# A change to a kernel

A Trainium2 kernel in raw Bass. Each change is traced through the code before it is run; then its result is given, and at the end why.

## The inputs

The reference program's inputs, by name, type and shape:

~~~text
L0_attn_x: float32 [8, 512, 128]
L0_attn_ln1_g: float32 [128]
L0_attn_ln1_b: float32 [128]
L0_attn_Wq: float32 [128, 1024]
L0_attn_Wk: float32 [128, 1024]
L0_attn_Wv: float32 [128, 1024]
L0_attn_Wo: float32 [1024, 128]
L0_attn_ln2_g: float32 [128]
L0_attn_ln2_b: float32 [128]
L0_attn_Wf1: float32 [128, 512]
L0_attn_Wf2: float32 [512, 128]
L0_ffn_gate_w: float32 [128, 8]
L0_ffn_gate_b: float32 [8]
L0_ffn_w1: float32 [8, 128, 512]
L0_ffn_b1: float32 [8, 512]
L0_ffn_w2: float32 [8, 512, 128]
L0_ffn_b2: float32 [8, 128]
~~~

## The kernel

This version passes the check below. Parts that the changes do not touch are left out, as marked.

~~~python
from contextlib import ExitStack
import concourse.bass as bass
from concourse import mybir
F32 = mybir.dt.float32
F32R = mybir.dt.float32r
BF16 = mybir.dt.bfloat16
U32 = mybir.dt.uint32
I32 = mybir.dt.int32
ALU = mybir.AluOpType
ACT = mybir.ActivationFunctionType
AX = mybir.AxisListType
P = 128
B, T, D = 8, 512, 128
CH = T // P
H, DH = 16, 64
PAIRS = H // 2
DV1 = DH + 1
NF = 4
F = NF * P
E = 8
TOKENS = B * T
# ... lines 22 to 34 left out
def build(nc, x_d, ln1_g, ln1_b, wq_d, wk_d, wv_d, wo_d, ln2_g, ln2_b, wf1_d, wf2_d,
# ... lines 36 to 39 left out
    with ExitStack() as ctx:
# ... lines 41 to 47 left out
        wo = [sb(f"wo_{k}", [P, PAIRS * D], F32R) for k in ("hi", "lo")]
# ... lines 49 to 57 left out
        before = sb("before", [P, P], BF16)
# ... lines 59 to 64 left out
        v_aug = sb("v_aug", [P, CH * H * DV1])
        va = v_aug[:, :].rearrange("p (c h j) -> p c h j", c=CH, h=H)
        hT = [[sb(f"hT{n}_{k}", [P, T], F32R) for k in ("hi", "lo")] for n in range(2)]
        h2T = [sb(f"h2T_{k}", [P, T], F32R) for k in ("hi", "lo")]
        gT = [sb(f"gT_{k}", [P, NF, T], F32R) for k in ("hi", "lo")]
        oT = [sb(f"oT_{k}", [P, T], F32R) for k in ("hi", "lo")]
        state = sb("state", [P, CH - 1, 2 * DV1])
# ... lines 72 to 84 left out
        ktok = chunks(take(T))
# ... lines 86 to 90 left out
        h32 = take(T)
# ... lines 92 to 104 left out
        x3_all = take(B * T)
        xc = x3_all.rearrange("p (b c d) -> p b c d", b=B, c=CH)
# ... lines 107 to 116 left out
        den = sb("den", [P, 4])
# ... lines 118 to 147 left out
        bank = [ctx.enter_context(nc.psum_tensor(f"bank{n}", [P, 512], F32)) for n in range(8)]
        bkA, bkB, bkC, bkE, bkF, bkG, bkH, bkY = bank
# ... lines 150 to 153 left out
        q_mm, k_mm, v_mm, sc_mm, kt_mm, u_mm, o_mm, ot_mm, wo_mm = (
            sem(n) for n in ("q_mm", "k_mm", "v_mm", "sc_mm", "kt_mm", "u_mm", "o_mm", "ot_mm", "wo_mm"))
        q_relu, q_exp, k_relu, k_exp, v_sb, kt_sb, ot_hi, yT_sb = (
            sem(n) for n in ("q_relu", "q_exp", "k_relu", "k_exp", "v_sb", "kt_sb", "ot_hi", "yT_sb"))
        q_phi, k_phi, a_msk, s_part, s_sb, o_den, o_sb, ot_lo = (
            sem(n) for n in ("q_phi", "k_phi", "a_msk", "s_part", "s_sb", "o_den", "o_sb", "ot_lo"))
# ... lines 160 to 163 left out
        h32_sb, h_hi, h_lo, x1_sb, xx_sb, h232_sb, h2_hi, h2_lo, gelu_sb, g_hi, g_lo = (
            sem(n) for n in ("h32_sb", "h_hi", "h_lo", "x1_sb", "xx_sb", "h232_sb", "h2_hi", "h2_lo", "gelu_sb",
                             "g_hi", "g_lo"))
        y2_sb, s3_sb, x3T_sb, lg_sb, lg_st, ex_sb, tp, rk, rt_sb, dup_sb, x3_st, sct = (
            sem(n) for n in ("y2_sb", "s3_sb", "x3T_sb", "lg_sb", "lg_st", "ex_sb", "tp", "rk", "rt_sb", "dup_sb",
# ... lines 169 to 190 left out
        def _(sp):
# ... lines 192 to 197 left out
            sp.dma_start(v_aug[:, 3072:4096].rearrange("p (t n) -> p t n", t=PAIRS),
                         wo_d.rearrange("(t p) n -> p t n", p=P)).then_inc(ld_w, 16)
            sp.dma_start(stage[:, 0, :], wf1_d).then_inc(ld_stage[0], 16)
            sp.dma_start(stage[:, 1, :].rearrange("p (t n) -> p t n", t=NF),
# ... lines 202 to 209 left out
            sp.dma_start(w2[:, :].rearrange("p (e t n) -> p e t n", e=E, t=NF),
# ... lines 211 to 217 left out
            def sequence(b, first, last):
                if not last:
# ... lines 220 to 224 left out
                if not first and not last:
# ... lines 226 to 231 left out
            with sp.Fori(1, B - 1) as b:
                sequence(b, False, False)
            sequence(B - 1, False, True)
# ... lines 235 to 237 left out
            store_x3(B - 2)
            store_x3(B - 1)
# ... lines 240 to 245 left out
            sp.wait_ge(sct, 16 * 2 * CH * B)
# ... lines 247 to 255 left out
            sp.wait_ge(x3_st, 16 * B)
# ... lines 257 to 275 left out
            with sp.Fori(2, B - 1, 2) as i:
# ... lines 277 to 279 left out
            store_group(B - 2, 0)
            store_group(B - 1, 1)
            for n in range(2):
                sp.wait_ge(out_st[n], 16 * (B // 2))
        @block.tensor
        def _(pe):
            def split3(out, w, wcols, m, mcols, first=True, last=True):
                pe.matmul(out, w[0][:, wcols], m[0][:, mcols], start=first, stop=False)
                pe.matmul(out, w[1][:, wcols], m[0][:, mcols], start=False, stop=False)
                return pe.matmul(out, w[0][:, wcols], m[1][:, mcols], start=False, stop=last)
            def blk(c, n=P):
                return slice(c * n, (c + 1) * n)
            ALLT = slice(0, T)
            def turn(out, src):
                for c in range(CH):
                    mm = pe.transpose(out[:, blk(c)], src(c), ident[:, :])
                return mm
            def q_proj(par, p):
                split3(bkA[:, :], wq, blk(p), hT[par], ALLT).then_inc(q_mm, 1)
            def k_proj(par, p):
                split3(bkB[:, :], wk, blk(p), hT[par], ALLT).then_inc(k_mm, 1)
            def v_proj(par, half, c):
                h, out = hT[par], bkC[:, :]
                pe.matmul(out, h[0][:, blk(c)], wv[0][:, blk(half, 512)], start=True, stop=False)
                pe.matmul(out, h[1][:, blk(c)], wv[0][:, blk(half, 512)], start=False, stop=False)
                pe.matmul(out, h[0][:, blk(c)], wv[1][:, blk(half, 512)], start=False, stop=True).then_inc(v_mm, 1)
            def front_t(b):
                pe.wait_ge(ln_x[0], b + 1)
                turn(bkE, lambda c: xln[:, c, :]).then_inc(f1_mm, 1)
            def otr():
                turn(bkC, lambda c: on[:, c, :]).then_inc(ot_mm, 1)
            def wo_acc(p):
                split3(bkY[:, :], wo, blk(p), oT, ALLT, first=(p == 0), last=(p == PAIRS - 1)).then_inc(wo_mm, 1)
            def y_t(b, out):
                pe.wait_ge(yT_sb, b + 1)
                turn(out, lambda c: colT[:, blk(c)]).then_inc(yt_mm, 1)
# ... lines 316 to 318 left out
            def ffn1(b, f, out):
                if f == 0:
                    pe.wait_ge(h2_lo, b + 1)
                split3(out[:, :], wf1, blk(f), h2T, ALLT).then_inc(ff1_mm, 1)
            def ffn2(b, out):
                for f in range(NF):
                    pe.wait_ge(g_lo, b * NF + f + 1)
                    g = [gT[0][:, f, :], gT[1][:, f, :]]
                    mm = split3(out[:, :], wf2, blk(f), g, ALLT, first=(f == 0), last=(f == NF - 1))
                mm.then_inc(ff2_mm, 1)
            def y2_t(b, out):
                pe.wait_ge(y2_sb, b + 1)
                turn(out, lambda c: colT[:, blk(c)]).then_inc(y2_mm, 1)
            def x3_t(b, out):
                pe.wait_ge(ln_x[2], b + 1)
                turn(out, lambda c: routed[:, c, 0, 0:D]).then_inc(x3_mm, 1)
            def gate(b, out):
                pe.wait_ge(x3T_sb, b + 1)
                for c in range(CH):
                    mm = pe.matmul(out[:, blk(c, E)], colT[:, blk(c)], gw[:, :], start=True, stop=True)
                mm.then_inc(gate_mm, 1)
            def ranks(b, out):
                pe.wait_ge(tp, (b + 1) * TP_STEPS)
                flat = chosen[:, :, :].rearrange("p c e -> p (c e)")
                pe.matmul(out[:, 0:CH * E], before[:, :], flat, start=True, stop=True)
# ... lines 344 to 381 stand in the diff
                    for h in range(2):
                        hs = slice(h * DH, (h + 1) * DH)
# ... lines 384 to 405 stand in the diff
                        pe.matmul(out[:, 0:2 * DV1], qT[cur][:, blk(c)], state[:, c - 1, :], start=True, stop=False)
                    for h in range(2):
                        mm = pe.matmul(out[:, blk(h, DV1)], am[h][:, c, :], va[:, c, 2 * p + h, :],
# ... lines 409 to 440 stand in the diff
            pe.wait_ge(cst, CST_ALL)
            front_t(0)
            pe.wait_ge(h_lo, 1)
            pe.wait_ge(wlo, 4)
            q_proj(0, 0)
            k_proj(0, 0)
            for c in range(CH):
                if c > 0:
                    pe.wait_ge(v_sb, c)
                v_proj(0, 0, c)
            sequence(0, 0, True, False)
            with pe.Fori(1, B - 2, 2) as b:
                sequence(b, 1, False, False)
                sequence(b + 1, 0, False, False)
            sequence(B - 1, 1, False, True)
            b = B - 1
            pe.wait_ge(o_sb, 2 * B * PAIRS)
            otr()
            pe.wait_ge(ot_lo, B * PAIRS)
            wo_acc(PAIRS - 1)
            y_t(b, bkF)
            h2_t(b, bkE)
            ffn1(b, 0, bkA)
            ffn1(b, 1, bkB)
            ffn1(b, 2, bkG)
            ffn1(b, 3, bkH)
            ffn2(b, bkC)
            y2_t(b, bkY)
            x3_t(b, bkA)
            gate(b, bkB)
            ranks(b, bkG)
# ... lines 472 to 474 left out
            X, L, M, Y = bank[0:2], bank[2:4], bank[4:6], bank[6:8]
# ... lines 476 to 492 left out
            def hidden_t(t, n, reuse):
# ... lines 494 to 496 left out
                for f in range(NF):
                    mm = pe.transpose(M[n % 2][:, blk(f)], hb[n % 2][:, blk(f)], ident[:, :])
                mm.then_inc(ht_mm, 1)
            def layer2(t, n, e, reuse):
# ... lines 501 to 503 left out
                for f in range(NF):
                    mm = pe.matmul(Y[n % 2][:, 0:D], hTe[n % 2][:, blk(f)], w2[:, bass.ds(e * F + f * D, D)],
                                   start=(f == 0), stop=(f == NF - 1))
                mm.then_inc(l2_mm, 1)
# ... lines 508 to 525 left out
        def _(act):
            def copy(out, src):
                return act.activation(out, src, ACT.Copy)
            def y_copy(b):
                act.wait_ge(wo_mm, PAIRS * (b + 1))
                copy(colT, bkY[:, :]).then_inc(yT_sb, 1)
            def h2_copy(b):
                act.wait_ge(h232_sb, b + 1)
                copy(h2T[0][:, :], h32).then_inc(h2_hi, 1)
            def gelus(b, fs, banks):
                for f in fs:
                    if f >= 2:
                        act.wait_ge(g_lo, b * NF + f - 1)
                    act.wait_ge(ff1_mm, b * NF + f + 1)
                    act.activation(g32[f % 2], banks[f][:, :], ACT.Gelu).then_inc(gelu_sb, 1)
            def y2_copy(b, src):
                act.wait_ge(ff2_mm, b + 1)
                copy(colT, src[:, :]).then_inc(y2_sb, 1)
            def x3_copy(b, src):
                act.wait_ge(x3_mm, b + 1)
                copy(colT, src[:, :]).then_inc(x3T_sb, 1)
            def gate_exp(b):
                act.wait_ge(lg_st, 2 * (b + 1))
                act.activation(pe_[:, :, :], lg[:, :, :], ACT.Exp).then_inc(ex_sb, 1)
            def ot_high(g):
                act.wait_ge(ot_mm, g)
                copy(oT[0][:, :], bkC[:, :]).then_inc(ot_hi, 1)
            def q_exps(g):
                act.wait_ge(q_mm, g + 1)
                act.activation(e_q, bkA[:, :], ACT.Relu, scale=-1.0).then_inc(q_relu, 1)
                act.wait_ge(q_relu, g + 1)
                act.activation(e_q, e_q, ACT.Exp, scale=-1.0).then_inc(q_exp, 1)
            def k_exps(g):
                act.wait_ge(k_mm, g + 1)
                act.activation(e_k, bkB[:, :], ACT.Relu, scale=-1.0).then_inc(k_relu, 1)
                act.wait_ge(k_relu, g + 1)
                act.activation(e_k, e_k, ACT.Exp, scale=-1.0).then_inc(k_exp, 1)
            def v_copy(n, half, c):
                act.wait_ge(v_mm, n)
                copy(va[:, c, half * 8:(half + 1) * 8, 0:DH],
# ... lines 566 to 609 stand in the diff
            act.wait_ge(ld_w, 64)
            for n, w in enumerate((wq, wk, wv, wo)):
                copy(w[0][:, :], v_aug[:, n * 1024:(n + 1) * 1024]).then_inc(whi, 1)
                if n == 1:
                    act.wait_ge(h32_sb, 1)
                    copy(hT[0][0][:, :], h32).then_inc(h_hi, 1)
            for n, w in enumerate((wf1, wf2)):
                act.wait_ge(ld_stage[n], 16)
                copy(w[0][:, :], stage[:, n, :]).then_inc(whi, 1)
            q_exps(0)
            k_exps(0)
            act.wait_ge(cst_dve, 1)
            for c in range(CH):
                v_copy(c + 1, 0, c)
            sequence(0, 0, True, False)
            with act.Fori(1, B - 2, 2) as b:
                sequence(b, 1, False, False)
                sequence(b + 1, 0, False, False)
            sequence(B - 1, 1, False, True)
            b = B - 1
            ot_high(B * PAIRS)
            y_copy(b)
            h2_copy(b)
            gelus(b, range(NF), {0: bkA, 1: bkB, 2: bkG, 3: bkH})
            y2_copy(b, bkC)
            x3_copy(b, bkA)
            gate_exp(b)
            X, M = bank[0:2], bank[4:6]
            HALF = F // 2
            def rows_hi(t, n, reuse):
# ... lines 640 to 642 left out
                copy(xT[n % 2][0][:, :], X[n % 2][:, 0:P]).then_inc(xt_hi, 1)
# ... lines 644 to 673 left out
            with act.Fori(2, B - 1, 2) as i:
# ... lines 675 to 677 left out
        def _(dve):
# ... lines 679 to 702 left out
            def front_apply(b):
                ln_apply(0, lambda c: xln[:, c, :], xln, b)
            def front_scale(b, reuse):
                dve.wait_ge(f1_mm, b + 1)
                if reuse:
                    dve.wait_ge(h_lo, b)
                dve.tensor_scalar(h32, bkE[:, :], cols[:, 0:1], cols[:, 1:2], ALU.mult, ALU.add).then_inc(h32_sb, 1)
            def front_low(b, par):
                dve.wait_ge(h_hi, b + 1)
                dve.wait_ge(h32_sb, b + 1)
                low(hT[par][1][:, :], h32, hT[par][0][:, :]).then_inc(h_lo, 1)
            def residual1(b, src):
                dve.wait_ge(yt_mm, b + 1)
                dve.wait_ge(ld_xres, 16 * (b + 1))
                dve.tensor_tensor(x1, bank_chunks(src), xres, ALU.add).then_inc(x1_sb, 1)
                dve.wait_ge(x1_sb, b + 1)
                dve.tensor_tensor(xx1, x1, xres, ALU.add).then_inc(xx_sb, 1)
                ln_stats(1, x1, b)
            def norm2(b):
                dve.wait_ge(xx_sb, b + 1)
                ln_apply(1, lambda c: x1[:, c, :], x1, b)
            def scale2(b, src, fronts):
                dve.wait_ge(h2_mm, b + 1)
                dve.wait_ge(h_lo, fronts)
                dve.tensor_scalar(h32, src[:, :], cols[:, 2:3], cols[:, 3:4], ALU.mult, ALU.add).then_inc(h232_sb, 1)
            def low2(b):
                dve.wait_ge(h2_hi, b + 1)
                dve.wait_ge(h232_sb, b + 1)
                low(h2T[1][:, :], h32, h2T[0][:, :]).then_inc(h2_lo, 1)
            def split_g(b, fs):
                for f in fs:
                    dve.wait_ge(gelu_sb, b * NF + f + 1)
                    dve.tensor_copy(gT[0][:, f, :], g32[f % 2]).then_inc(g_hi, 1)
                for f in fs:
                    dve.wait_ge(g_hi, b * NF + f + 1)
                    low(gT[1][:, f, :], g32[f % 2], gT[0][:, f, :]).then_inc(g_lo, 1)
            def residual2(b, src):
                dve.wait_ge(y2_mm, b + 1)
                dve.tensor_tensor(xx1, bank_chunks(src), xx1, ALU.add).then_inc(s3_sb, 1)
                dve.wait_ge(s3_sb, b + 1)
                ln_stats(2, xx1, b)
            def norm3(b):
                ln_apply(2, lambda c: routed[:, c, 0, 0:D], xx1, b)
            def logits(b, src):
                dve.wait_ge(gate_mm, b + 1)
# ... lines 748 to 754 stand in the diff
                                  ALU.subtract).then_inc(lg_st, 1)
            def top2(b):
                apart(dve)
                dve.wait_ge(ex_sb, b + 1)
                for c in range(CH):
                    ins = dve.max(top[:, c, :], pe_[:, c, :])
                ins.then_inc(tp, 1)
                apart(dve)
                dve.wait_ge(tp, TP_STEPS * b + 1)
                for c in range(CH):
                    ins = dve.max_index(topi[:, c, :], top[:, c, :], pe_[:, c, :])
                dve.tensor_tensor(wsum[:, :], top[:, :, 0], top[:, :, 1], ALU.add).then_inc(tp, 1)
                dve.wait_ge(tp, TP_STEPS * b + 2)
                dve.reciprocal(wsum[:, :], wsum[:, :])
                for k in range(2):
                    ins = dve.tensor_tensor(onehot[:, k, :, :],
                                            topi[:, :, k:k + 1].broadcast_to([P, CH, E]),
                                            iota_e[:, :].unsqueeze(1).broadcast_to([P, CH, E]), ALU.is_equal)
                ins.then_inc(tp, 1)
                dve.wait_ge(tp, TP_STEPS * b + 3)
                dve.tensor_tensor(routed[:, :, :, D + 1], top[:, :, 0:2],
                                  wsum[:, :].unsqueeze(2).broadcast_to([P, CH, 2]), ALU.mult)
                dve.tensor_tensor(chosen[:, :, :], onehot[:, 0, :, :], onehot[:, 1, :, :], ALU.add).then_inc(tp, 1)
            def place(b, src):
                dve.wait_ge(rank_mm, b + 1)
                n = [b * RK_STEPS]
                def then(ins):
                    n[0] = n[0] + 1
                    ins.then_inc(rk, 1)
                    dve.wait_ge(rk, n[0])
                tot = src[:, CH * E:2 * CH * E].rearrange("p (c e) -> p c e", c=CH)
                then(dve.tensor_copy(base[:, 0, :], base[:, CH, :]))
                for c in range(CH):
                    then(dve.tensor_tensor(base[:, c + 1, :], tot[:, c, :], base[:, c, :], ALU.add))
                then(dve.tensor_tensor(rank[:, :, :], src[:, 0:CH * E].rearrange("p (c e) -> p c e", c=CH),
                                       base[:, 0:CH, :], ALU.add))
                for k in range(2):
                    then(dve.tensor_tensor(prod[:, k, :, :], rank[:, :, :], onehot[:, k, :, :], ALU.mult))
                then(dve.tensor_copy(routed[:, :, :, D].bitcast(U32), dest[:, :, :]))
                then(dve.tensor_scalar(dest[:, :, :], dest[:, :, :], float(2 * T), None, ALU.add))
                then(dve.tensor_reduce(slot_f[:, :, :], prod[:, :, :, :], AX.X, ALU.add))
                dve.tensor_copy(slot[:, :, :], slot_f[:, :, :]).then_inc(rt_sb, 1)
            def phi(out, pre, e):
                return dve.scalar_tensor_tensor(out=out, in0=pre[:, :], scalar=0.0, in1=e, op0=ALU.max, op1=ALU.add)
            def q_phis(g, gp):
                dve.wait_ge(q_exp, g + 1)
                phi(qT[gp], bkA, e_q).then_inc(q_phi, 1)
            def k_phis(g, gp):
                dve.wait_ge(k_exp, g + 1)
                phi(kT[gp], bkB, e_k).then_inc(k_phi, 1)
            def ot_low(g):
                dve.wait_ge(ot_hi, g)
                low(oT[1][:, :], bkC[:, :], oT[0][:, :]).then_inc(ot_lo, 1)
            def normalise(g, bk, half):
                dve.wait_ge(o_mm, 2 * g + half + 1)
                o4 = bk[:, 0:4 * DV1].rearrange("p (x j) -> p x j", x=4)
                i = 4 * g + 2 * half
                dve.tensor_scalar(den[:, :], o4[:, :, DH], EPS_DEN, None, ALU.max).then_inc(o_den, 1)
                dve.wait_ge(o_den, i + 1)
                dve.reciprocal(rden[:, :], den[:, :]).then_inc(o_den, 1)
                dve.wait_ge(o_den, i + 2)
                dve.tensor_tensor(on[:, 2 * half:2 * half + 2, :].rearrange("p c (h j) -> p (c h) j", h=2),
                                  o4[:, :, 0:DH], rden[:, :].unsqueeze(2).broadcast_to([P, 4, DH]),
                                  ALU.mult).then_inc(o_sb, 1)
            def states(g):
                dve.wait_ge(u_mm, g + 1)
                for c in range(CH - 1):
                    for h in range(2):
                        hs, js = slice(h * DH, (h + 1) * DH), slice(h * DV1, (h + 1) * DV1)
                        u = bkH[hs, 260 + c * DV1:260 + (c + 1) * DV1]
                        if c == 0:
                            ins = dve.tensor_copy(state[hs, 0, js], u)
                        else:
                            ins = dve.tensor_tensor(state[hs, c, js], u, state[hs, c - 1, js], ALU.add)
                    if c < CH - 2:
                        ins.then_inc(s_part, 1)
                        dve.wait_ge(s_part, 2 * g + c + 1)
# ... lines 832 to 891 stand in the diff
            front_scale(0, False)
            for n, w in enumerate((wq, wk)):
                dve.wait_ge(whi, n + 1)
                low(w[1][:, :], v_aug[:, n * 1024:(n + 1) * 1024], w[0][:, :]).then_inc(wlo, 1)
            front_low(0, 0)
            for n, w in ((2, wv), (3, wo)):
                dve.wait_ge(whi, n + 1)
                low(w[1][:, :], v_aug[:, n * 1024:(n + 1) * 1024], w[0][:, :]).then_inc(wlo, 1)
            dve.wait_ge(wlo, 4)
            dve.memset(va[:, :, :, DH:DV1], 1.0).then_inc(cst_dve, 1)
            for n, w in enumerate((wf1, wf2)):
                dve.wait_ge(whi, n + 5)
                low(w[1][:, :], stage[:, n, :], w[0][:, :]).then_inc(wlo, 1)
            q_phis(0, 0)
            k_phis(0, 0)
            dve.wait_ge(cst, CST_ALL)
            dve.tensor_scalar(base[:, CH, :], iota_e[:, :], float(REGION), None, ALU.mult)
            dve.tensor_copy(pads[:, :, D].bitcast(U32), padf[:, E:2 * E]).then_inc(pads_dmy, 1)
            dve.wait_ge(dmy_st, 32)
            sequence(0, 0, True, False)
            with dve.Fori(1, B - 2, 2) as b:
                sequence(b, 1, False, False)
                sequence(b + 1, 0, False, False)
            sequence(B - 1, 1, False, True)
            b = B - 1
            ot_low(B * PAIRS)
            residual1(b, bkF)
            norm2(b)
            scale2(b, bkE, B)
            low2(b)
            split_g(b, (0, 1))
            split_g(b, (2, 3))
            residual2(b, bkY)
            norm3(b)
            logits(b, bkB)
            top2(b)
            place(b, bkG)
# ... lines 929 to 953 left out
            X, L, M, Y = bank[0:2], bank[2:4], bank[4:6], bank[6:8]
# ... lines 955 to 1004 left out
                dve.wait_ge(c_r, i + 1)
                dve.scalar_tensor_tensor(out=nmr[k][:, :], in0=mv[k][:, :, 0], scalar=-1.0, in1=rs_c[k][:, :], op0=ALU.mult,
                                         op1=ALU.mult).then_inc(c_nb, 1)
            dve.wait_ge(ld_x3, 16)
            group(0, 0, False)
            group(1, 1, False)
            bias_of(0, 0)
            bias_of(1, 1)
            with dve.Fori(2, B - 1, 2) as i:
                for k in range(2):
                    group(i + k, k, True)
                for k in range(2):
                    bias_of(i + k, k)
        @block.gpsimd
        def _(pool):
            def count(v):
                return v if isinstance(v, int) else pool.snap(pool.to_reg(v))
            def rstds(k, i):
                nth = count(i + 1)
                apart(pool)
                pool.wait_ge(ln_mv[k], nth)
                pool.tensor_scalar(ve[k][:, :], mv[k][:, :, 1], EPS_LN, 1.0, ALU.add, ALU.mult).then_inc(ln_ve[k], 1)
                apart(pool)
# ... lines 1028 to 1039 stand in the diff
                    for k in range(2):
                        pool.indirect_dma_start(rows_d, bass.IndirectOffsetOnAxis(slot[:, k, c:c + 1], 0),
                                                routed[:, c, k, :], None).then_inc(sct, 16)
                pool.wait_ge(sct, count(2 * CH * 16 * (b + 1)))
            pool.wait_ge(nh_set, 1)
            rstds(0, 0)
            n = [0]
            def then(ins, wait=True):
                n[0] += 1
                ins.then_inc(cst, 1)
                if wait:
                    pool.wait_ge(cst, n[0])
            then(pool.memset(ident[:, :], 0.0))
            then(pool.affine_select(out=ident[:, :], in_=ident[:, :], compare_op=ALU.not_equal, fill=1.0, base=0,
                                    pattern=[[-1, P]], channel_multiplier=1), False)
            then(pool.memset(causal[:, :], 1.0))
            then(pool.affine_select(out=causal[:, :], in_=causal[:, :], compare_op=ALU.is_ge, fill=0.0, base=0,
                                    pattern=[[1, P]], channel_multiplier=-1), False)
            then(pool.memset(ones_b[:, :], 1.0))
            then(pool.affine_select(out=before[:, :], in_=ones_b[:, :], compare_op=ALU.is_gt, fill=0.0, base=0,
                                    pattern=[[1, P]], channel_multiplier=-1), False)
            fl = dict(allow_small_or_imprecise_dtypes=True)
# ... lines 1062 to 1072 left out
            def sequence(b, first, last):
                if not last:
# ... lines 1075 to 1080 left out
            with pool.Fori(1, B - 1) as b:
                sequence(b, False, False)
            sequence(B - 1, False, True)
            rstds(1, B - 1)
            rstds(2, B - 1)
            scatter(B - 1)
            def store(t, k):
                nth = count(t + 1)
                apart(pool)
                pool.wait_ge(yw_sb, nth)
# ... lines 1091 to 1101 left out
            def rs(i, k):
                nth = count(i + 1)
                apart(pool)
                pool.wait_ge(c_mv, nth)
                pool.tensor_scalar(ve[k][:, :], mv[k][:, :, 1], EPS_LN, 1.0, ALU.add, ALU.mult).then_inc(c_ve, 1)
                pool.wait_ge(c_ve, nth)
# ... lines 1108 to 1112 left out
            with pool.Fori(2, B - 1, 2) as i:
# ... lines 1114 to 1120 left out
def kernel(**inputs):
# ... lines 1122 to 1130 left out
    args.append(nc.dram_tensor("out", (B, T, D), F32, kind="ExternalOutput").ap())
# ... lines 1132 to 1134 left out
~~~

## The check

Each version is built for the chip and then run in the instruction-level simulator with its race detector on. The run must end, and the outputs must be finite and agree with the reference within bounds. A version can fail by a data race, a semaphore race, a deadlock, NaN or inf, wrong values, a read of memory that it has not written, or a refusal by the build. The simulator fills memory that was never written with NaN and refuses most reads of bytes that still belong to an earlier tile. The race detector takes semaphore waits and drains, with what follows from them, as order. Queue order serves between TensorE's matmuls and transposes, except in the row-tile case below; on another engine it does not order a compute instruction's write after an earlier compute instruction's read, whatever the distance. It also counts as data races, when nothing orders them, two engines on one PSUM bank and 32-partition quadrant, reads included; two matmuls from different row tiles of one tiling mode into one bank and quadrant; and two Pool instructions in which different Q7 cores both read or both write the same 16 partitions, the cores being counted from each operand's start partition. A wait on an engine's compute instruction covers its earlier compute instructions. Most reads of SBUF or PSUM bytes last written under another tensor's name are refused, padding included.

## Change 1, to the kernel above

~~~diff
--- before.py
+++ after.py
@@ -344,38 +344,31 @@
                 pe.matmul(out[:, CH * E:2 * CH * E], ones_b[:, :], flat, start=True, stop=True).then_inc(rank_mm, 1)
             def step(b, par, p, first, last):
                 g = b * PAIRS + p
+                cur = p % 2
                 begin = first and p == 0
-                cur = g_par = p % 2
-                pe.wait_ge(v_sb, 2 * CH * B if last and p > CH else CH + g)
-                if not begin:
-                    pe.wait_ge(o_sb, 2 * g)
-                    otr()
+                nxt = not (last and p == PAIRS - 1)
+                npar = par if p < PAIRS - 1 else 1 - par
                 pe.wait_ge(q_phi, g + 1)
                 pe.wait_ge(k_phi, g + 1)
-                if p == 2 and not last:
+                if p == 3 and not last:
                     pe.wait_ge(h32_sb, b + 2)
                 if not first:
-                    done = {3: (gelu_sb, b * NF - 2), 4: (gelu_sb, b * NF), 5: (y2_sb, b), 6: (x3T_sb, b)}
-                    if p in done:
-                        pe.wait_ge(*done[p])
+                    done = {0: [(lg_sb, b), (rt_sb, b)], 2: [(x1_sb, b)], 3: [(h232_sb, b)],
+                            4: [(gelu_sb, b * NF - 2)], 5: [(gelu_sb, b * NF)], 6: [(y2_sb, b), (s3_sb, b)],
+                            7: [(x3T_sb, b)]}
+                    for what, count in done.get(p, []):
+                        pe.wait_ge(what, count)
                 for h in range(2):
-                    if h == 1 and not first:
-                        done = {1: (x1_sb, b), 2: (h232_sb, b), 3: (gelu_sb, b * NF - 2), 4: (gelu_sb, b * NF),
-                                5: (s3_sb, b), 6: (lg_sb, b), 7: (rt_sb, b)}
-                        if p in done:
-                            pe.wait_ge(*done[p])
                     hs = slice(h * DH, (h + 1) * DH)
                     for c in range(CH):
                         mm = pe.matmul((bkE, bkF)[h][:, blk(c)], kT[cur][hs, blk(c)], qT[cur][hs, blk(c)],
                                        start=True, stop=True)
                     mm.then_inc(sc_mm, 1)
-                if not begin:
-                    pe.wait_ge(ot_lo, g)
+                pe.wait_ge(v_sb, 2 * CH * B if last and p > CH else CH + g)
                 turn(bkC, lambda c: kT[cur][:, blk(c)]).then_inc(kt_mm, 1)
-                if not begin:
-                    if p == 1 and not first:
-                        pe.wait_ge(yT_sb, b)
-                    wo_acc((p - 1) % PAIRS)
+                if nxt:
+                    q_proj(npar, (p + 1) % PAIRS)
+                    k_proj(npar, (p + 1) % PAIRS)
                 pe.wait_ge(kt_sb, g + 1)
                 pe.wait_ge(v_sb, 2 * CH * b + (CH if p < PAIRS // 2 else 2 * CH))
                 for c in range(CH - 1):
@@ -384,22 +377,9 @@
                         mm = pe.matmul(bkH[hs, 260 + c * DV1:260 + (c + 1) * DV1], ktok[:, c, hs],
                                        va[:, c, 2 * p + h, :], start=True, stop=True)
                 mm.then_inc(u_mm, 1)
-                nxt = not (last and p == PAIRS - 1)
-                npar = par if p < PAIRS - 1 else 1 - par
-                if nxt:
-                    q_proj(npar, (p + 1) % PAIRS)
-                pe.wait_ge(a_msk, 2 * g + 1)
-                if p == 1 and not last:
-                    front_t(b + 1)
-                if not first:
-                    if p == 2:
-                        ffn1(b - 1, 0, bkE)
-                    if p == 3:
-                        ffn1(b - 1, 2, bkE)
-                    if p == 4:
-                        ffn2(b - 1, bkE)
-                    if p == 5:
-                        x3_t(b - 1, bkE)
+                if not begin:
+                    pe.wait_ge(o_sb, 2 * g)
+                    otr()
                 pe.wait_ge(a_msk, 2 * g + 2)
                 def outputs(c, out):
                     if c > 0:
@@ -409,32 +389,44 @@
                                        start=(c == 0), stop=(c == 0 or h == 1))
                     return mm
                 outputs(0, bkG[:, 0:130])
+                if p == 2 and not last:
+                    front_t(b + 1)
+                if not first:
+                    if p == 1:
+                        y_t(b - 1, bkE)
+                    if p == 3:
+                        ffn1(b - 1, 0, bkE)
+                        ffn1(b - 1, 1, bkF)
+                    if p == 4:
+                        ffn1(b - 1, 2, bkE)
+                        ffn1(b - 1, 3, bkF)
+                    if p == 5:
+                        ffn2(b - 1, bkE)
+                    if p == 7:
+                        gate(b - 1, bkE)
                 pe.wait_ge(s_sb, g + 1)
                 outputs(1, bkG[:, 130:260]).then_inc(o_mm, 1)
-                if nxt:
-                    k_proj(npar, (p + 1) % PAIRS)
+                outputs(2, bkH[:, 0:130])
+                outputs(3, bkH[:, 130:260]).then_inc(o_mm, 1)
+                if not begin:
+                    pe.wait_ge(ot_lo, g)
+                    if p == 1 and not first:
+                        pe.wait_ge(yT_sb, b)
+                    wo_acc((p - 1) % PAIRS)
                 if not first:
-                    if p == 0:
-                        y_t(b - 1, bkF)
-                    if p == 1:
+                    if p == 2:
                         h2_t(b - 1, bkF)
-                    if p == 2:
-                        ffn1(b - 1, 1, bkF)
-                    if p == 3:
-                        ffn1(b - 1, 3, bkF)
-                    if p == 4:
+                    if p == 5:
                         y2_t(b - 1, bkF)
-                    if p == 5:
-                        gate(b - 1, bkF)
                     if p == 6:
+                        x3_t(b - 1, bkF)
+                    if p == 7:
                         ranks(b - 1, bkF)
                 if p < CH:
                     v_proj(par, 1, p)
                 elif not last:
                     pe.wait_ge(h_lo, b + 2)
                     v_proj(1 - par, 0, p - CH)
-                outputs(2, bkH[:, 0:130])
-                outputs(3, bkH[:, 130:260]).then_inc(o_mm, 1)
             def sequence(b, par, first, last):
                 for p in range(PAIRS):
                     step(b, par, p, first, last)
@@ -566,44 +558,40 @@
                      bkC[:, :].rearrange("p (h j) -> p h j", h=8)).then_inc(v_sb, 1)
             def step(b, par, p, first, last):
                 g = b * PAIRS + p
+                if p == 3 and not first:
+                    h2_copy(b - 1)
+                act.wait_ge(kt_mm, g + 1)
+                copy(ktok, bkC[:, :].rearrange("p (c d) -> p c d", c=CH)).then_inc(kt_sb, 1)
+                if not (last and p == PAIRS - 1):
+                    act.wait_ge(q_phi, g + 1)
+                    q_exps(g + 1)
+                    act.wait_ge(k_phi, g + 1)
+                    k_exps(g + 1)
                 if not (first and p == 0):
                     ot_high(g)
-                act.wait_ge(kt_mm, g + 1)
-                copy(ktok, bkC[:, :].rearrange("p (c d) -> p c d", c=CH)).then_inc(kt_sb, 1)
+                if p == 2 and not last:
+                    act.wait_ge(h32_sb, b + 2)
+                    copy(hT[1 - par][0][:, :], h32).then_inc(h_hi, 1)
                 if not first:
                     if p == 0:
                         y_copy(b - 1)
-                    if p == 6:
+                    if p == 3:
+                        gelus(b - 1, (0, 1), {0: bkE, 1: bkF})
+                    if p == 4:
+                        gelus(b - 1, (2, 3), {2: bkE, 3: bkF})
+                    if p == 5:
+                        y2_copy(b - 1, bkE)
+                    if p == 7:
                         gate_exp(b - 1)
-                nxt = not (last and p == PAIRS - 1)
-                if nxt:
-                    act.wait_ge(q_phi, g + 1)
-                    q_exps(g + 1)
-                if p == 1 and not last:
-                    act.wait_ge(h32_sb, b + 2)
-                    copy(hT[1 - par][0][:, :], h32).then_inc(h_hi, 1)
-                if not first:
-                    if p == 4:
-                        y2_copy(b - 1, bkE)
-                    if p == 5:
-                        x3_copy(b - 1, bkE)
-                if nxt:
-                    act.wait_ge(k_phi, g + 1)
-                    k_exps(g + 1)
                 if p < CH:
                     v_copy(g + CH + 1, 1, p)
                 elif not last:
                     v_copy(g + CH + 1, 0, p - CH)
+                if p == 6 and not first:
+                    x3_copy(b - 1, bkF)
                 if last:
                     act.wait_ge(ld_stage[p % 2], 16 * (p // 2 + 2))
                     copy(w1[0][:, p * F:(p + 1) * F], stage[:, p % 2, :]).then_inc(w1hi, 1)
-                if not first:
-                    if p == 1:
-                        h2_copy(b - 1)
-                    if p == 2:
-                        gelus(b - 1, (0, 1), {0: bkE, 1: bkF})
-                    if p == 3:
-                        gelus(b - 1, (2, 3), {2: bkE, 3: bkF})
             def sequence(b, par, first, last):
                 for p in range(PAIRS):
                     step(b, par, p, first, last)
@@ -748,7 +736,7 @@
                 dve.tensor_tensor(lg[:, :, :], src[:, 0:CH * E].rearrange("p (c e) -> p c e", c=CH),
                                   gb[:, :].unsqueeze(1).broadcast_to([P, CH, E]), ALU.add
                                   ).then_inc(lg_sb, 1)
-                dve.wait_ge(lg_sb, b + 1)
+                dve.wait_ge(lg_sb, b + 2)
                 dve.tensor_reduce(lmax[:, :], lg[:, :, :], AX.X, ALU.max).then_inc(lg_st, 1)
                 dve.wait_ge(lg_st, 2 * b + 1)
                 dve.tensor_tensor(lg[:, :, :], lg[:, :, :], lmax[:, :].unsqueeze(2).broadcast_to([P, CH, E]),
@@ -832,60 +820,62 @@
                 ins.then_inc(s_sb, 1)
             def step(b, par, p, first, last):
                 g = b * PAIRS + p
-                if not (first and p == 0):
-                    ot_low(g)
+                nxt = not (last and p == PAIRS - 1)
                 for h in range(2):
                     dve.wait_ge(sc_mm, 2 * g + h + 1)
                     dve.tensor_tensor(am[h], bank_chunks((bkE, bkF)[h]),
                                       causal[:, :].unsqueeze(1).broadcast_to([P, CH, P]), ALU.mult).then_inc(a_msk, 1)
+                if not first:
+                    if p == 2:
+                        norm2(b - 1)
+                    if p == 3:
+                        low2(b - 1)
+                    if p == 4:
+                        split_g(b - 1, (0, 1))
+                    if p == 5:
+                        split_g(b - 1, (2, 3))
+                if nxt:
+                    q_phis(g + 1, (p + 1) % 2)
+                states(g)
+                if nxt:
+                    k_phis(g + 1, (p + 1) % 2)
+                if not (first and p == 0):
+                    ot_low(g)
+                if p == 2 and not last:
+                    front_scale(b + 1, True)
+                if not first:
+                    if p == 1:
+                        residual1(b - 1, bkE)
+                    if p == 6:
+                        norm3(b - 1)
+                    if p == 7:
+                        logits(b - 1, bkE)
+                normalise(g, bkG, 0)
+                if p == 2 and not last:
+                    front_low(b + 1, 1 - par)
+                if p == 7 and not first:
+                    top2(b - 1)
+                normalise(g, bkH, 1)
                 if p == 0 and not last:
                     front_stats(b + 1)
+                if p == 1 and not last:
+                    front_apply(b + 1)
                 if not first:
-                    if p == 1:
-                        norm2(b - 1)
                     if p == 2:
-                        low2(b - 1)
-                    if p == 3:
-                        split_g(b - 1, (0, 1))
-                    if p == 4:
-                        split_g(b - 1, (2, 3))
+                        scale2(b - 1, bkF, B if last else b + 2)
                     if p == 5:
-                        norm3(b - 1)
-                states(g)
-                if p == 1 and not last:
-                    front_scale(b + 1, True)
-                if not first and p == 6:
-                    top2(b - 1)
-                normalise(g, bkG, 0)
-                nxt = not (last and p == PAIRS - 1)
-                if nxt:
-                    q_phis(g + 1, (p + 1) % 2)
-                normalise(g, bkH, 1)
-                if nxt:
-                    k_phis(g + 1, (p + 1) % 2)
-                if p == 0 and not last:
-                    front_apply(b + 1)
-                if p == 1 and not last:
-                    front_low(b + 1, 1 - par)
+                        residual2(b - 1, bkF)
+                    if p == 7:
+                        place(b - 1, bkF)
                 if last:
                     dve.wait_ge(w1hi, p + 1)
                     low(w1[1][:, p * F:(p + 1) * F], stage[:, p % 2, :], w1[0][:, p * F:(p + 1) * F]).then_inc(w1lo, 1)
-                if not first:
-                    if p == 0:
-                        residual1(b - 1, bkF)
-                    if p == 1:
-                        scale2(b - 1, bkF, B if last else b + 2)
-                    if p == 4:
-                        residual2(b - 1, bkF)
-                    if p == 5:
-                        logits(b - 1, bkF)
-                    if p == 6:
-                        place(b - 1, bkF)
             def sequence(b, par, first, last):
                 for p in range(PAIRS):
                     step(b, par, p, first, last)
-            dve.memset(state[:, :, :], 0.0)
+            dve.memset(state[:, :, :], 0.0).then_inc(lg_sb, 1)
             dve.memset(neg_half[:, :], -0.5).then_inc(nh_set, 1)
+            dve.memset(den[:, :], 1.0).then_inc(rt_sb, 1)
             front_stats(0)
             front_apply(0)
             dve.wait_ge(ld_small, 16 * 6)
@@ -1028,12 +1018,12 @@
                 pool.wait_ge(ln_ve[k], nth)
                 pool.tensor_tensor(rstd[k][:, :], ve[k][:, :], neg_half[:, :], ALU.pow).then_inc(ln_r[k], 1)
             def scatter(b):
-                nth, stored = count(b + 1), count(16 * (b + 1))
+                nth, placed, stored = count(b + 1), count(b + 2), count(16 * (b + 1))
                 apart(pool)
                 pool.wait_ge(ln_x[2], nth)
                 pool.tensor_copy(routed[:, :, 1, 0:D], routed[:, :, 0, 0:D]).then_inc(dup_sb, 1)
                 apart(pool)
-                pool.wait_ge(rt_sb, nth)
+                pool.wait_ge(rt_sb, placed)
                 pool.wait_ge(dup_sb, nth)
                 pool.wait_ge(x3_st, stored)
                 for c in range(CH):
~~~

### Trace

1. The diff, hunk by hunk.
- PE `step`, head: `otr()` and `wo_acc` leave the head; the `done` waits merge before the score matmuls into bkE/bkF; the `v_sb` wait moves before `turn(bkC)`; `q_proj` (bkA) and `k_proj` (bkB) follow it.
- PE middle: `otr()` (bkC, `o_sb`) now follows the u matmuls; the `a_msk, 2g+1` wait goes.
- PE tail: `front_t`, `y_t`, `ffn1`, `ffn2`, `gate` after `outputs(0)`; outputs 2 and 3 (bkH), `wo_acc` (bkY), `h2_t`, `y2_t`, `x3_t`, `ranks`, `v_proj` (bkC) last.
- ACT `step`: reordered; `x3_copy` reads bkF.
- DVE `logits`: waits `lg_sb` b+2.
- DVE `step`: reordered; prologue memsets give `lg_sb` and `rt_sb` one extra increment; new `den` memset.
- Pool `scatter`: waits `rt_sb` b+2.

2. The shifted counts. After the prologue `lg_sb` = `rt_sb` = 1; `logits(b')` and `place(b')` raise them to b'+2. PE at p=0 waits for value b. At b=1 the memset meets it and no earlier gate exists. At b=2 value 2 comes from `logits(0)` and `place(0)`, run at (b=1, p=7), the last readers of bkE and bkF. At b=7 value 7 comes from sequence 5, run at (6, 7). `scatter(b)` with b+2 matches `place(b)`. All increments come from the DVE. The counts agree.

3. bkC. Users per step: `turn` (kt), `otr`, `v_proj`. `turn` follows `v_sb >= CH+g`: g=0 needs 4, the prologue copies; g=1 needs 5, `v_copy(g+CH+1)` of step 0; for b=7, p>4 it needs 64, reached at g=59. `otr` follows `kt_sb, g+1`. `v_proj` follows `ot_lo, g`, which itself waits `ot_hi`; at g=0 `kt_sb` covers it. Each write is behind the last read.

4. bkA, bkB, qT, kT. `q_proj(g+1)` and `k_proj(g+1)` follow `q_phi, g+1` and `k_phi, g+1` at the head, and those phis wait on the exps, so both readers are done. `q_phis(g+1)` writes the other parity, last read in step g-1, which precedes `q_mm` on PE. At p=7, `hT[1-par]` is read behind `h_lo, b+2`, waited at p=4..6. Closed by those waits.

5. bkH, u matmuls against `normalise(g-1, bkH, 1)`. The u matmuls of step g write `bkH[hs, 260+c*65 : ...]`, with hs 0:64 and 64:128, so all four quadrants. `normalise(g-1, bkH, 1)` reads `bkH[:, 0:260]` on all 128 partitions and ends with `o_sb` reaching 2g. In the passing code `pe.wait_ge(o_sb, 2 * g)` stood at the head of the step. It now stands after `mm.then_inc(u_mm, 1)`. Does another wait order the u matmuls behind that read? The PE waits before them in step g, apart from a second `v_sb` wait and, at p=3, `h32_sb, b + 2`, are:
- `q_phi, g+1` and `k_phi, g+1`: `q_phis(g)` and `k_phis(g)` now sit in DVE step g-1 before both `normalise` calls. Formerly `k_phis` followed `normalise(g, bkH, 1)`.
- `v_sb, CH+g`: an ACT copy waiting on `v_mm` only; at g=1 ACT's earlier waits for the DVE in step g-1 are `q_phi, g` and `k_phi, g`, older still.
- `kt_sb, g+1`: ACT waits `kt_mm` only.
- the `done` list, absent for b=0.
PE waits in step g-1: `a_msk, 2g`, `s_sb, g`, `ot_lo, g-1`, all DVE instructions ahead of `normalise(g-1, bkG, 0)`.

6. Trip g=1 (b=0, p=1). PE step 0 issues `outputs(3)` with `o_mm` = 2 and `v_proj(0,1,0)`. PE step 1 waits `q_phi` 2, `k_phi` 2, `v_sb` 5, `kt_sb` 2, `v_sb` 4, then writes bkH columns 260..454. DVE step 0 reads bkH columns 0..259 in `normalise(0, bkH, 1)` after `o_mm` 2. The latest DVE instruction known to PE is `k_phis(1)`, two `normalise` calls earlier. The first later link, `o_sb, 2`, comes after the write. The Trainium skill, "PSUM — Partial Sum Buffer", states that two engines on one bank and quadrant collide even at disjoint columns, and the check counts such a pair as a data race. The pair is unordered on every schedule. The same holds at g=2, 3 and 4; from p=5 of b=0 on, `h_lo, b+2` only reaches `front_low` at p=2.

7. Is there anything earlier, in the prologue or step 0? The `den` memset is followed on the DVE by waits such as `ln_stats` chains whose lines are left out; `normalise(0)` writes `den` after `o_mm`, and `front_scale`, `wlo` waits on later DVE instructions cover the memset (`dve.wait_ge(wlo, 4)`). Operand is fp32 SBUF, legal. In step 0, `outputs(2)` writes bkH after `s_sb, 1`, so after `states(0)` read it. `outputs(0)` of step 1 writes bkG after `o_sb, 2`. Both close.

8. Score matmuls. h=0 uses rows 0:64 into bkE, h=1 rows 64:128 into bkF: different banks. Their writes in step g need the masks of g-1, covered by `a_msk, 2g` in step g-1. The masks rewrite `am[h]` after `sc_mm`, which follows `outputs(3)` of g-1 on PE. `states(g)` rewrites `state` after `u_mm`, likewise later on PE.

9. Deadlock in sequence 0? PE step 1 waits `o_sb` 2 after the u matmuls; DVE step 0 needs only `o_mm` 2 and, at p=0, `front_stats` later. DVE step 1: masks, `q_phis(2)` needs ACT `q_exps(2)`, which needs `q_mm` 3, issued before any blocking PE wait. `ot_low(1)` needs `otr`, behind `o_sb` 2, met. At p=2 `front_t(1)` waits `ln_x[0]` 2, from `front_apply(1)` at the end of DVE step 1; `front_scale` precedes `normalise`, but `f1_mm` comes before `o_mm` on PE. No cycle forms.

10. Later sequences, briefly. p=0: ACT `y_copy` waits `wo_mm` 8b, from `wo_acc(7)` behind `ot_lo`, behind `ot_high`, which precedes `y_copy`. p=3: PE waits `h232_sb`, ACT `h2_copy`, DVE `low2`, then `ffn1` on `h2_lo`: ordered. p=5: `ffn2` waits `g_lo` up to 4, from `split_g(2,3)` early in DVE step 5; `y2_t` waits `y2_sb`, ACT after `ot_high`. p=7: `gate` writes bkE after `a_msk`; `ranks` waits `tp`, and `top2` comes after `normalise(bkG)` and needs `gate_exp`. `place` follows `rank_mm`. These chains resolve, and all lie after g=1 in any case.

11. Weighing. The counts of step 2 agree and no cycle was found before g=1. The first fault is that of steps 5 and 6: the u matmuls into bkH at g=1 have no order against the DVE reads of bkH in `normalise(0, bkH, 1)`, since `o_sb, 2 * g` moved below them and `k_phis` moved above the read. The missing order does not depend on timing. The forecast is a data race, a PSUM bank conflict on bkH between TensorE and VectorE.

Verdict before the run: it fails with a data race (chance of passing: 5 in 100).

### Result

The version failed with a data race.

~~~text
PsumBankConflict: PSUM bank conflict (core 0): PE WRITE(bank6) and the earlier DVE READ(bank6) both use PSUM bank 6, partitions 0-31, and nothing orders them: the earlier instruction is DVE instruction #44 and engine PE is only synchronized with DVE instructions through #38.
Prior Instruction I-4860 : DVE TensorTensor wait:S[o_den]>=4 out=[dt.float32@work_set+3840:[[9728, 128], [1, 256]]] in=[dt.float32@bank6_set:[[512, 128], [65, 4], [1, 64]], dt.float32@rden_set:[[4, 128], [1, 4], [0, 64]]] op=AluOpType.mult  update:S[o_sb]++1
Current Instruction I-726 :  PE Matmult wait:S[v_sb]>=4 out=[dt.float32@bank6_set+260:[[512, 64], [1, 65]]] in=[dt.float32@v_aug_set+130:[[4160, 128], [1, 65]], dt.float32@work_set+2048:[[9728, 128], [1, 64]]] start_tensor_calc=True stop_tensor_calc=True tile_size=(128, 64) tile_position=(0, 0) 
~~~

## Trying a fix

Steps 5 and 6 of the trace found this fault: bank6 is bkH, the PE Matmult at column offset 260 is the first u matmul of g=1, and DVE #44, with o_den>=4, is the last read of normalise(0, bkH, 1). The wait on o_sb belongs before the u matmuls.

~~~diff
--- before.py
+++ after.py
@@ -370,4 +370,6 @@
                     q_proj(npar, (p + 1) % PAIRS)
                     k_proj(npar, (p + 1) % PAIRS)
+                if not begin:
+                    pe.wait_ge(o_sb, 2 * g)
                 pe.wait_ge(kt_sb, g + 1)
                 pe.wait_ge(v_sb, 2 * CH * b + (CH if p < PAIRS // 2 else 2 * CH))
@@ -379,5 +381,4 @@
                 mm.then_inc(u_mm, 1)
                 if not begin:
-                    pe.wait_ge(o_sb, 2 * g)
                     otr()
                 pe.wait_ge(a_msk, 2 * g + 2)
~~~

The wait for o_sb 2g puts every bkH read of step g-1 before the u matmuls, and still covers otr and outputs(0). Those DVE reads need only PE work of step g-1 and the projections issued in it, so no cycle arises. No count changes. The remaining risk is a later fault that the stop at g=1 hid, mainly through buffers and waits in left-out lines. Chance of passing: 82 in 100.

The patched version passed the check.

The pass confirms that moving the `o_sb` wait up cures the bkH conflict and that the stop at g=1 hid no deadlock or other fault that the check finds; it was not run on a chip. "need only PE work of step g-1" is too narrow: DVE instructions ahead of `normalise(g, bkH, 1)` also wait for ACT, among them `q_phis` and `k_phis` for `q_exp` and `k_exp`, `ot_low` for `ot_hi`, and at p=7 `top2` for `ex_sb`. The patch gives up the overlap of the u matmuls with that normalise; scores, `turn` and projections keep theirs.

## Why change 1 failed

The rule comes from the check and the message: two engines on one bank and quadrant need an order. In the passing kernel `pe.wait_ge(o_sb, 2 * g)` at the head of `step` gave it to these lines. `pe.wait_ge(k_phi, g + 1)` gave it too, because `k_phis(g + 1, (p + 1) % 2)` stood after `normalise(g, bkH, 1)` on the DVE. The change took away both: it moved the first wait below the u matmuls and `k_phis` above the read. The Trainium skill, "PSUM — Partial Sum Buffer", adds that colliding readers mostly get wrong data, with an error status. On a chip the read would be at risk whenever the two accesses overlap in time (not run).

The trace in hindsight. Steps 5 and 6 decided it, with the right pair, bank and trip. Step 6 stands on both points that look doubtful. "The same holds at g=2, 3 and 4": at g=3 the new `pe.wait_ge(h32_sb, b + 2)` follows `front_scale(1)` in DVE step 2 and so covers `normalise(1, bkH, 1)`, but not `normalise(2, bkH, 1)`, so the claim stands. "reads bkH columns 0..259" is true of the whole call: `den` reads up to column 3×65+64 = 259, but the reported instruction ends at 258; the union is right. Step 9 is too narrow in two places: DVE step 0 also waits for `sc_mm`, `u_mm` and ACT's `q_exp` and `k_exp`, not only `o_mm` 2, and `q_mm` 3 is not issued "before any blocking PE wait", since `q_phi` 2, `k_phi` 2 and `v_sb` 5 are waited for first. These waits are all fed by work ahead of them, so its conclusion holds. Step 7 leaned on left-out `ln_stats` lines before closing on `wlo`; step 10 passed over `h2_t`, whose lines are left out, and gave the p=7 chains without counts; its "`g_lo` up to 4" is right only at b=1, since `ffn2(b - 1)` waits for up to 4b. The result settles that nothing stopped the run before g=1; the pass of the patched version bears out that the later chains resolve.

To carry over. When a semaphore wait is moved down in a reordered TensorE step, list every PSUM bank written between its old and new place and find another wait that orders each write behind the other engines' last access to that bank and quadrant, disjoint columns included. When the instruction that a wait counts is moved up on its own engine, ask again which accesses the wait still covers.
